# Attend phase, tensor engine: scheduling of the forward value products and the start-up sequence before the pair loop

A Trainium2 kernel in raw Bass, reviewed for correctness before it was run.

## The reference

~~~python
import numpy as np
import jax
import jax.numpy as jnp
def _softmax(x, axis=-1):
    return jax.nn.softmax(x, axis=axis)
def _gelu(x):
    return jax.nn.gelu(x, approximate=True)
def _silu(x):
    return jax.nn.silu(x)
def _sigmoid(x):
    return jax.nn.sigmoid(x)
def _layernorm(x, axis=-1, eps=1e-05):
    m = jnp.mean(x, axis=axis, keepdims=True)
    v = jnp.var(x, axis=axis, keepdims=True)
    return (x - m) / jnp.sqrt(v + eps)
def _scatter_add(tgt, idx, src, axis=0):
    return tgt.at[idx].add(src)
def _segment_sum(src, seg, n):
    return jax.ops.segment_sum(src, seg, n)
kernel_name = 'mk_audio_tower_d1_tok_audfeat256_r4_f00f58'
def setup_inputs(seed: int=0):
    np.random.seed(seed)
    _w = jnp.asarray
    def _rec_inputs():
        import jax
        import jax.numpy as jnp
        _rk = jax.random.key(seed)
        x = jax.random.uniform(jax.random.fold_in(_rk, 1), (8, 4, 750), jnp.float32, 0.0, 0.999986)
        return x
    x = _rec_inputs()
    def _L0_tok_setup():
        import jax, jax.numpy as jnp
        import numpy as np
        T = 8
        key = jax.random.key(seed)
        ks = jax.random.split(key, 9)
        bs, dims, L, d = (16, 4, 512, 64)
        x = jax.random.uniform(ks[0], (bs, dims, L), dtype=jnp.float32)
        s_in = 1.0 / np.sqrt(dims)
        s_d = 1.0 / np.sqrt(d)
        W1 = jax.random.uniform(ks[1], (d, dims), minval=-s_in, maxval=s_in, dtype=jnp.float32)
        b1 = jax.random.uniform(ks[2], (d,), minval=-s_in, maxval=s_in, dtype=jnp.float32)
        W2 = jax.random.uniform(ks[3], (d, d), minval=-s_d, maxval=s_d, dtype=jnp.float32)
        b2 = jax.random.uniform(ks[4], (d,), minval=-s_d, maxval=s_d, dtype=jnp.float32)
        W3 = jax.random.uniform(ks[5], (d, dims), minval=-s_in, maxval=s_in, dtype=jnp.float32)
        b3 = jax.random.uniform(ks[6], (d,), minval=-s_in, maxval=s_in, dtype=jnp.float32)
        W4 = jax.random.uniform(ks[7], (d, d), minval=-s_d, maxval=s_d, dtype=jnp.float32)
        b4 = jax.random.uniform(ks[8], (d,), minval=-s_d, maxval=s_d, dtype=jnp.float32)
        return dict(x=x, W1=W1, b1=b1, W2=W2, b2=b2, W3=W3, b3=b3, W4=W4, b4=b4)
    _L0_tok_all = _L0_tok_setup()
    _L0_tok_in = {k: v for k, v in _L0_tok_all.items() if k in ('W1', 'b1', 'W2', 'b2', 'W3', 'b3', 'W4', 'b4')}
    del _L0_tok_all
    def _L0_attn_setup():
        import jax, jax.numpy as jnp
        import numpy as np
        D_MODEL = 64
        N_HEAD = 8
        def _l1_scores(q, k):
            scale = 1.0 / np.sqrt(q.shape[-1]).astype(np.float32)
            q_sbhw = q.transpose(1, 0, 2, 3)
            def one_query(qs):
                return -jnp.sum(jnp.abs(qs[:, None, :, :] - k), axis=-1) * scale
            s = jax.lax.map(one_query, q_sbhw)
            return s.transpose(1, 0, 2, 3)
        key = jax.random.key(seed)
        ks = jax.random.split(key, 3)
        b, t = (4, 250)
        x = jax.random.normal(ks[0], (b, t, D_MODEL), jnp.float32)
        wqv_w = 0.005 * jax.random.normal(ks[1], (3 * N_HEAD * D_MODEL, D_MODEL), jnp.float32)
        wqv_b = jnp.zeros((3 * N_HEAD * D_MODEL,), jnp.float32)
        wk = 0.005 * jnp.ones((N_HEAD, D_MODEL), jnp.float32)
        fanin_w = 0.005 * jax.random.normal(ks[2], (D_MODEL, D_MODEL), jnp.float32)
        fanin_b = jnp.zeros((D_MODEL,), jnp.float32)
        return dict(x=x, wqv_w=wqv_w, wqv_b=wqv_b, wk=wk, fanin_w=fanin_w, fanin_b=fanin_b)
    _L0_attn_all = _L0_attn_setup()
    _L0_attn_in = {k: v for k, v in _L0_attn_all.items() if k in ('wqv_w', 'wqv_b', 'wk', 'fanin_w', 'fanin_b')}
    del _L0_attn_all
    def _L0_ffn_setup():
        import jax, jax.numpy as jnp
        import numpy as np
        B, S, D, H, E, K = (8, 2048, 64, 256, 8, 2)
        key = jax.random.key(seed)
        ks = jax.random.split(key, 7)
        s_in = 1.0 / np.sqrt(D)
        s_hid = 1.0 / np.sqrt(H)
        return {'x': jax.random.normal(ks[0], (B, S, D), dtype=jnp.float32), 'Wg': jax.random.uniform(ks[1], (E, D), jnp.float32, -s_in, s_in), 'bg': jax.random.uniform(ks[2], (E,), jnp.float32, -s_in, s_in), 'W1': jax.random.uniform(ks[3], (E, H, D), jnp.float32, -s_in, s_in), 'b1': jax.random.uniform(ks[4], (E, H), jnp.float32, -s_in, s_in), 'W2': jax.random.uniform(ks[5], (E, D, H), jnp.float32, -s_hid, s_hid), 'b2': jax.random.uniform(ks[6], (E, D), jnp.float32, -s_hid, s_hid)}
    _L0_ffn_all = _L0_ffn_setup()
    _L0_ffn_in = {k: v for k, v in _L0_ffn_all.items() if k in ('Wg', 'bg', 'W1', 'b1', 'W2', 'b2')}
    del _L0_ffn_all
    return {'x': x, 'L0_tok_W1': _L0_tok_in['W1'], 'L0_tok_b1': _L0_tok_in['b1'], 'L0_tok_W2': _L0_tok_in['W2'], 'L0_tok_b2': _L0_tok_in['b2'], 'L0_tok_W3': _L0_tok_in['W3'], 'L0_tok_b3': _L0_tok_in['b3'], 'L0_tok_W4': _L0_tok_in['W4'], 'L0_tok_b4': _L0_tok_in['b4'], 'L0_attn_wqv_w': _L0_attn_in['wqv_w'], 'L0_attn_wqv_b': _L0_attn_in['wqv_b'], 'L0_attn_wk': _L0_attn_in['wk'], 'L0_attn_fanin_w': _L0_attn_in['fanin_w'], 'L0_attn_fanin_b': _L0_attn_in['fanin_b'], 'L0_ffn_Wg': _L0_ffn_in['Wg'], 'L0_ffn_bg': _L0_ffn_in['bg'], 'L0_ffn_W1': _L0_ffn_in['W1'], 'L0_ffn_b1': _L0_ffn_in['b1'], 'L0_ffn_W2': _L0_ffn_in['W2'], 'L0_ffn_b2': _L0_ffn_in['b2']}
def reference(x, L0_tok_W1, L0_tok_b1, L0_tok_W2, L0_tok_b2, L0_tok_W3, L0_tok_b3, L0_tok_W4, L0_tok_b4, L0_attn_wqv_w, L0_attn_wqv_b, L0_attn_wk, L0_attn_fanin_w, L0_attn_fanin_b, L0_ffn_Wg, L0_ffn_bg, L0_ffn_W1, L0_ffn_b1, L0_ffn_W2, L0_ffn_b2):
    import jax
    import jax.numpy as jnp
    def _L0_tok_ref(x, W1, b1, W2, b2, W3, b3, W4, b4):
        import jax, jax.numpy as jnp
        import numpy as np
        T = 8
        a = jnp.einsum('bdl,od->blo', x, W1) + b1
        bs, L, d = a.shape
        zcol = jnp.zeros((bs, 1, d), a.dtype)
        shift_r = lambda v: jnp.concatenate([zcol, v[:, :-1]], axis=1)
        shift_l = lambda v: jnp.concatenate([v[:, 1:], zcol], axis=1)
        up = jnp.zeros_like(a)
        down = jnp.zeros_like(a)
        for _ in range(T):
            up = jax.nn.relu(a + shift_r(up) @ W2.T + b2)
            down = jax.nn.relu(a + shift_l(down) @ W2.T + b2)
        c = jnp.einsum('bdl,od->blo', x, W3) + b3
        miu = jax.nn.relu(c + (shift_r(up) @ W4.T + b4) + (shift_l(down) @ W4.T + b4))
        return miu
    def _L0_attn_ref(x, wqv_w, wqv_b, wk, fanin_w, fanin_b):
        import jax, jax.numpy as jnp
        import numpy as np
        D_MODEL = 64
        N_HEAD = 8
        def _l1_scores(q, k):
            scale = 1.0 / np.sqrt(q.shape[-1]).astype(np.float32)
            q_sbhw = q.transpose(1, 0, 2, 3)
            def one_query(qs):
                return -jnp.sum(jnp.abs(qs[:, None, :, :] - k), axis=-1) * scale
            s = jax.lax.map(one_query, q_sbhw)
            return s.transpose(1, 0, 2, 3)
        b, t, d = x.shape
        h = N_HEAD
        v = (x @ wqv_w.T + wqv_b).reshape(b, t, 3 * h, d)
        q, vf, vb = (v[:, :, :h], v[:, :, h:2 * h], v[:, :, 2 * h:])
        k = x[:, :, None, :] * wk[None, None]
        a = _l1_scores(q, k)
        a = jnp.concatenate([a, jnp.zeros((b, 1, t, h), a.dtype)], axis=1)
        a = jax.nn.softmax(a, axis=1)[:, :t]
        bf = jnp.einsum('bsdh,bshw->bdhw', a, vf)
        bb = jnp.einsum('bdsh,bshw->bdhw', a, vb)
        o = (bf + bb).sum(axis=2).reshape(b, t, d)
        y = o * jax.nn.sigmoid(1.702 * o)
        y = y @ fanin_w.T + fanin_b
        return x + y
    def _L0_ffn_ref(x, Wg, bg, W1, b1, W2, b2):
        import jax, jax.numpy as jnp
        import numpy as np
        B, S, D, H, E, K = (8, 2048, 64, 256, 8, 2)
        gate_scores = jnp.einsum('bsd,ed->bse', x, Wg) + bg
        topk_scores, topk_idx = jax.lax.top_k(gate_scores, K)
        topk_probs = jax.nn.softmax(topk_scores, axis=-1)
        combine = jnp.sum(topk_probs[..., None] * jax.nn.one_hot(topk_idx, E, dtype=x.dtype), axis=-2)
        out = jnp.zeros_like(x)
        for e in range(E):
            h = jax.nn.relu(jnp.einsum('bsd,hd->bsh', x, W1[e]) + b1[e])
            y = jnp.einsum('bsh,dh->bsd', h, W2[e]) + b2[e]
            out = out + combine[..., e:e + 1] * y
        return out
    h = _L0_tok_ref(x, L0_tok_W1, L0_tok_b1, L0_tok_W2, L0_tok_b2, L0_tok_W3, L0_tok_b3, L0_tok_W4, L0_tok_b4)
    h = h + _L0_attn_ref(_layernorm(h, axis=-1), L0_attn_wqv_w, L0_attn_wqv_b, L0_attn_wk, L0_attn_fanin_w, L0_attn_fanin_b)
    h = h + _L0_ffn_ref(_layernorm(h, axis=-1), L0_ffn_Wg, L0_ffn_bg, L0_ffn_W1, L0_ffn_b1, L0_ffn_W2, L0_ffn_b2)
    return h
_drawn_inputs = setup_inputs
def setup_inputs(seed=0):
    import zlib
    import numpy as np
    out = dict(_drawn_inputs(seed))
    spreads = {'L0_attn_wqv_b': (0.0, 0.8),
     'L0_attn_wk': (0.004999999888241291, 0.6),
     'L0_attn_fanin_b': (0.0, 0.1)}
    factors = {'L0_attn_wqv_w': 8.0, 'L0_attn_fanin_w': 7.112, 'L0_ffn_b1': 4.009, 'L0_ffn_b2': 3.09}
    for name, (base, spread) in spreads.items():
        noise = np.random.default_rng([zlib.crc32(name.encode()), seed]).standard_normal(out[name].shape)
        drawn = base * np.exp(spread * noise) if base else spread * noise
        out[name] = jnp.asarray(drawn.astype(out[name].dtype))
    for name, factor in factors.items():
        out[name] = (out[name] * factor).astype(out[name].dtype)
    return out
~~~

## The kernel before

This version passed the check below.

Parts that the change does not touch are left out, as marked.

~~~python
import concourse.bass as bass
from concourse import mybir
from contextlib import ExitStack
F32 = mybir.dt.float32
BF16 = mybir.dt.bfloat16
ALU = mybir.AluOpType
ACT = mybir.ActivationFunctionType
AX = mybir.AxisListType
B, DIMS, L, D = 8, 4, 750, 64
TOK = B * L
ROUNDS = 8
HALF = L // 2
CH = 125
NC = TOK // CH
NH = 8
HP = NH // 2
NE, HID = 8, 256
EPS = 1e-5
HALF_NH = NH // 2
ROWS = 16
NT = -(-HALF // ROWS)
LROWS = HALF - ROWS * (NT - 1)
GROUP = 8
NG = NT // GROUP
NBLK = -(-L // 32)
LBLK = L - 32 * (NBLK - 1)
RING = 6
ACT_NUM, ACT_DEN = 7, 16
WIN = 2 * ROWS + ROWS - 1
TINY = 2.0 ** -60
TC = B * HALF
EC = 500
NQC = TC // EC
NCC = TC // CH
SUB = EC // CH
PRODUCTS = ((0, 0), (0, 1), (1, 0), (1, 1), (0, 2), (2, 0))
LOW = -3.0e38
# ... lines 38 to 44 left out
def build(nc, A, out):
    scratch_qk = nc.dram_tensor("scratch_qk", (B * HP, 128, L), F32, kind="Internal").ap()
    scratch_ks = nc.dram_tensor("scratch_ks", (NH * 3, TOK), BF16, kind="Internal").ap()
    scratch_x = nc.dram_tensor("scratch_x", (128, B, HALF), F32, kind="Internal").ap()
    scratch_v = nc.dram_tensor("scratch_v", (TOK, 2 * NH * D), F32, kind="Internal").ap()
    whole = ExitStack()
    with whole:
        def sbuf(ctx, name, shape, dt=F32):
            return ctx.enter_context(nc.sbuf_tensor(name, shape, dt))
        def psum(ctx, name, shape):
            return ctx.enter_context(nc.psum_tensor(name, shape, F32))
        def semaphore(ctx, name):
            return ctx.enter_context(nc.semaphore(name))
# ... lines 58 to 64 left out
def phase_tokens(nc, A, sbuf, psum, semaphore, hx, oacc, window, select, scratch_x, scratch_qk, scratch_ks, scratch_v):
    with ExitStack() as ctx:
# ... lines 67 to 86 left out
        weights = semaphore(ctx, "weights")
        w_split = semaphore(ctx, "w_split")
        signs_made = semaphore(ctx, "signs_made")
        with ExitStack() as inner:
# ... lines 91 to 95 left out
            loaded = semaphore(inner, "loaded")
            zeroed = semaphore(inner, "zeroed")
            cleared = semaphore(inner, "cleared")
            summed = semaphore(inner, "summed")
            kept_act = semaphore(inner, "kept_act")
            kept_vec = semaphore(inner, "kept_vec")
            mixed = semaphore(inner, "mixed")
            h_act = semaphore(inner, "h_act")
            h_vec = semaphore(inner, "h_vec")
            chain = semaphore(inner, "chain_a")
            NLOAD = 6
            NWB = 9
# ... lines 108 to 258 left out
        with ExitStack() as inner:
# ... lines 260 to 275 left out
            mean_sum = semaphore(inner, "mean_sum")
            var_sum = semaphore(inner, "var_sum")
            cen_made = semaphore(inner, "cen_made")
            sq_made = semaphore(inner, "sq_made")
            std_made = semaphore(inner, "std_made")
            rstd_made = semaphore(inner, "rstd_made")
            spread_made = semaphore(inner, "spread_made")
            eps_set = semaphore(inner, "eps_set")
            x_made = semaphore(inner, "x_made")
            x_first = semaphore(inner, "x_first")
            x_left = semaphore(inner, "x_left")
            x_second = semaphore(inner, "x_second")
            x_third = semaphore(inner, "x_third")
            signed = semaphore(inner, "signed")
            signed_kept = semaphore(inner, "signed_kept")
            zero_set = semaphore(inner, "zero_set")
            ks_sum = semaphore(inner, "ks_sum")
            ks_kept = semaphore(inner, "ks_kept")
            part = semaphore(inner, "part")
            q_sum = semaphore(inner, "q_sum")
            q_made = semaphore(inner, "q_made")
            v_sum = semaphore(inner, "v_sum")
            v_made = semaphore(inner, "v_made")
            xs_stored = semaphore(inner, "xs_stored")
            ks_stored = semaphore(inner, "ks_stored")
            q_stored = [semaphore(inner, f"q_stored{k}") for k in range(len(qs))]
            v_stored = [semaphore(inner, f"v_stored{k}") for k in range(len(vs))]
            NQS, NVS = len(qs), len(vs)
            PARTS = HALF // CH
            NVC = B * PARTS
# ... lines 306 to 317 left out
            with nc.Block() as block:
                @block.sync
                def _(sp):
# ... lines 321 to 324 left out
                    for b in range(B):
# ... lines 326 to 333 left out
                        if b in (3, 5, 7):
                            k = (b - 3) // 2
                            sp.wait_ge(part, (1, 3, 5)[k])
                            for a in range(2):
                                sp.dma_start(rows_ks[k, a], kparts[k][NH * a:NH * a + NH, :]
# ... lines 339 to 424 left out
                def _(pool):
# ... lines 426 to 431 left out
                    pool.wait_ge(ks_kept, NQC)
                    pool.tensor_copy(kparts[0][:, :], ks32[:, :]).then_inc(part, 1)
                    pool.wait_ge(part, 1)
                    pool.tensor_tensor(ks32[:, :], ks32[:, :], kparts[0][:, :], ALU.subtract).then_inc(part, 1)
                    pool.wait_ge(part, 2)
                    pool.tensor_copy(kparts[1][:, :], ks32[:, :]).then_inc(part, 1)
                    pool.wait_ge(part, 3)
                    pool.tensor_tensor(ks32[:, :], ks32[:, :], kparts[1][:, :], ALU.subtract).then_inc(part, 1)
                    pool.wait_ge(part, 4)
                    pool.tensor_copy(kparts[2][:, :], ks32[:, :]).then_inc(part, 1)
                @block.scalar
                def _(act):
# ... lines 444 to 482 left out
                        act.activation(ks32[:, cols(c)], ks_bank(c), ACT.Identity, bias=bqs[:, :]).then_inc(ks_kept, 1)
                    for b in range(1, B):
                        q(b)
                @block.vector
                def _(vec):
                    def center(c):
                        vec.wait_ge(mean_sum, c + 1)
                        vec.tensor_tensor(cen[:, cols(c)], ht[:, cols(c)], mean_bank(c), ALU.subtract).then_inc(cen_made, 1)
                    def invert(c):
                        vec.wait_ge(std_made, c + 1)
                        vec.reciprocal(rstd[:, SUB * c:SUB * c + SUB, :], std[:, SUB * c:SUB * c + SUB, :]).then_inc(rstd_made, 1)
                    def normal(c):
                        vec.wait_ge(spread_made, c + 1)
                        vec.tensor_tensor(xt[:, cols(c)], cen[:, cols(c)], spread_bank(c), ALU.mult).then_inc(x_made, 1)
                    def rest(c):
                        vec.wait_ge(x_first, c + 1)
                        vec.tensor_tensor(sq[:, cols(c)], xt[:, cols(c)], xp[0][:, cols(c)], ALU.subtract).then_inc(x_left, 1)
                    def third(c):
                        vec.wait_ge(x_second, c + 1)
                        vec.tensor_tensor(xp[2][:, cols(c)], sq[:, cols(c)], xp[1][:, cols(c)], ALU.subtract).then_inc(x_third, 1)
                    for c in range(NQC + 6):
                        if c < NQC:
                            center(c)
                        if 0 <= c - 2 < NQC:
                            invert(c - 2)
                        if 0 <= c - 3 < NQC:
                            normal(c - 3)
                        if 0 <= c - 5 < NQC:
                            rest(c - 5)
                        if 0 <= c - 6 < NQC:
                            third(c - 6)
                    for c in range(NVC):
                        if c >= NVS:
                            vec.wait_ge(v_stored[c % NVS], 16 * (c // NVS))
                        for f in range(2):
                            vec.wait_ge(v_sum, 2 * c + f + 1)
                            vec.tensor_tensor(vs[c % NVS][:, :, f * 512:(f + 1) * 512], pv[f][0:CH, :, :],
                                              bv[0:CH, f * 512:(f + 1) * 512].unsqueeze(1).to_broadcast([CH, 2, 512]),
                                              ALU.add).then_inc(v_made, 1)
def phase_attend(nc, sbuf, psum, semaphore, oacc, window, select, scratch_x, scratch_qk, scratch_ks, scratch_v):
    with ExitStack() as ctx:
        ring = sbuf(ctx, "ring", [128, RING, HALF_NH, L])
        qx = [sbuf(ctx, f"qx{k}", [128, HALF_NH, L]) for k in range(2)]
        xs = [sbuf(ctx, f"xs{k}", [128, 2, HALF]) for k in range(2)]
        ksum = [sbuf(ctx, f"ksum{k}", [128, L], BF16) for k in range(2)]
        vb = [sbuf(ctx, f"vb{k}", [128, NT, D]) for k in range(2)]
        vf = [sbuf(ctx, f"vf{k}", [128, NBLK, D]) for k in range(2)]
        ex = [sbuf(ctx, f"ex{k}", [128, 32 * NBLK]) for k in range(2)]
        ext = [sbuf(ctx, f"ext{k}", [128, NBLK, 2, GROUP, ROWS]) for k in range(2)]
        zsum = sbuf(ctx, "zsum", [128, 2])
        rz = sbuf(ctx, "rz", [128, 2])
        zero = ext[1][0:8, :, :, :, :].rearrange("p k h t r -> p (k h t r)")
        sc = [psum(ctx, f"sc{k}", [128, 2, 512]) for k in range(2)]
        acc = [psum(ctx, f"acc{k}", [128, 512]) for k in range(2)]
        kept = psum(ctx, "kept", [128, 2, 512])
        vset = semaphore(ctx, "vset")
        turn_c = semaphore(ctx, "turn_c")
        pair_in = [semaphore(ctx, f"pair_in{k}") for k in range(2)]
        halves_made = semaphore(ctx, "halves_made")
        made_vec = semaphore(ctx, "made_vec")
        made_act = semaphore(ctx, "made_act")
        ring_free = semaphore(ctx, "ring_free")
        sums_made = semaphore(ctx, "sums_made")
        bank_set = semaphore(ctx, "bank_set")
        ex_made = semaphore(ctx, "ex_made")
        z_made = semaphore(ctx, "z_made")
        rz_made = semaphore(ctx, "rz_made")
        a_made = semaphore(ctx, "a_made")
        ext_made = semaphore(ctx, "ext_made")
        group_done = semaphore(ctx, "group_done")
        o_kept = semaphore(ctx, "o_kept")
        NPAIR = 2 * B
        NLOADS = 2 + 4 + 4 * HALF_NH + 2 * HALF_NH
        NA = made_before(HALF, True)
        NV = HALF - NA
        EXP_AT, FILL_AT, Z_AT, RZ_AT, A_AT, EXT_AT, KEEP_AT = 6, 8, 9, 10, 12, 14, 15
        BACK_AT, FORWARD_AT = 2, 5
        def rows(t):
            return LROWS if t == NT - 1 else ROWS
        def at(place, i, t):
            return i == min(place, rows(t) - 1)
        def flat(buf):
            return buf.rearrange("p j c -> p (j c)")
        with nc.Block() as block:
            @block.sync
            def _(sp):
                sp.sem_inc(group_done, NG)
                sp.sem_inc(ex_made, 1)
                sp.sem_inc(a_made, 1)
                sp.sem_inc(o_kept, 1)
                sp.wait_ge(vset, 1)
                with sp.Fori(0, B) as b:
                    for g in range(2):
                        n = b * 2 + g
                        sp.wait_ge(group_done, n * NG + 1)
                        sp.sem_inc(turn_c, 1)
                        sp.dma_start(ksum[g][0:3 * HALF_NH, :], scratch_ks[3 * HALF_NH * g:3 * HALF_NH * (g + 1),
                                                               bass.ds(b * L, L)]).then_inc(pair_in[g], 16)
                        sp.dma_start(xs[g][:, 0, :], scratch_x[:, bass.ds(b, 1), :].rearrange("p o c -> p (o c)")).then_inc(pair_in[g], 16)
                        for dup in range(2):
                            for k in range(2):
                                sp.dma_start(qx[g][64 * dup:64 * dup + 64, k:HALF_NH:2, :],
                                             scratch_qk[bass.ds(n * 2, 2), 64 * k:64 * k + 64, :]
                                             .rearrange("o p c -> p o c")).then_inc(pair_in[g], 16)
                        for j in range(HALF_NH):
                            head = HALF_NH * g + j
                            cols = slice(NH * D + head * D, NH * D + head * D + D)
                            for h in range(2):
                                p0 = 32 * j + ROWS * h
                                sp.dma_start(vb[g][p0:p0 + ROWS, 0:NT - 1, :],
                                             scratch_v[bass.ds(b * L + h * HALF, ROWS * (NT - 1)), cols]
                                             .rearrange("(t p) d -> p t d", p=ROWS)).then_inc(pair_in[g], 16)
                                sp.dma_start(vb[g][p0:p0 + LROWS, NT - 1, :],
                                             scratch_v[bass.ds(b * L + (h * HALF + ROWS * (NT - 1)), LROWS),
                                                       cols]).then_inc(pair_in[g], 16)
                        for j in range(HALF_NH):
                            head = HALF_NH * g + j
                            cols = slice(head * D, head * D + D)
                            sp.dma_start(vf[g][32 * j:32 * j + 32, 0:NBLK - 1, :],
                                         scratch_v[bass.ds(b * L, 32 * (NBLK - 1)), cols]
                                         .rearrange("(t p) d -> p t d", p=32)).then_inc(pair_in[g], 16)
                            sp.dma_start(vf[g][32 * j:32 * j + LBLK, NBLK - 1, :],
                                         scratch_v[bass.ds(b * L + 32 * (NBLK - 1), LBLK), cols]).then_inc(pair_in[g], 16)
                sp.wait_ge(group_done, NPAIR * NG + 1)
                sp.sem_inc(pair_in[0], 16 * NLOADS)
            @block.tensor
            def _(pe):
                def back(T, g, t, b):
                    pe.wait_ge(a_made, T + 3)
                    if t == 0:
                        pe.wait_ge(o_kept, b * 2 + (g + 1))
                    for u in range(4):
                        h, w0 = u // 2, 32 * (u % 2)
                        pe.matmul(acc[g][32 * u:32 * u + 32, 0:HALF], vb[g][:, t, w0:w0 + 32],
                                  ex[t % 2][:, h * HALF:(h + 1) * HALF],
                                  start=(t == 0), stop=False, skip_group_check=True)
                def forward(T, g, q, part, parts):
                    if part == 0:
                        pe.wait_ge(ext_made, T + 2)
                    cols = min(GROUP * ROWS, HALF - q * GROUP * ROWS)
                    buf = ext[(NG * g + q) % 2]
                    for k in range(part * NBLK // parts, (part + 1) * NBLK // parts):
                        for u in range(4):
                            h, w0 = u // 2, 32 * (u % 2)
                            mm = pe.matmul(acc[g][32 * u:32 * u + 32, GROUP * ROWS * q:GROUP * ROWS * q + cols],
                                           vf[g][:, k, w0:w0 + 32],
                                           buf[:, k, h, :, :].rearrange("p t r -> p (t r)")[:, 0:cols],
                                           start=False, stop=(q == NG - 1 and k == NBLK - 1), skip_group_check=True)
                    if part == parts - 1:
                        mm.then_inc(group_done, 1)
                def sums(g, b):
                    pe.wait_ge(pair_in[g], b * (16 * NLOADS) + 16 * NLOADS)
                    for h in range(2):
                        for j in range(HALF_NH):
                            mm = pe.matmul(kept[32 * j:32 * j + 32, h, 0:HALF], select[:, 32 * j:32 * j + 32],
                                           ksum[g][:, h * HALF:(h + 1) * HALF], start=True, stop=True)
                    mm.then_inc(sums_made, 1)
                def tile(n, g, t, b):
                    T = n * NT + t
                    bank = sc[t % 2]
                    pe.wait_ge(bank_set, T + 1)
                    if t == NT - 1:
                        pe.wait_ge(bank_set, (n + 1) * NT)
                        sums(1 - g, b + g)
                    for i in range(rows(t)):
                        k = ROWS * t + i
                        if on_scalar(k):
                            pe.wait_ge(made_act, n * NA + made_before(k + 1, True))
                        else:
                            pe.wait_ge(made_vec, n * NV + made_before(k + 1, False))
                        slot = (HALF * g + k) % RING
                        for h in range(2):
                            for j in range(HALF_NH):
                                mm = pe.matmul(bank[32 * j:32 * j + 32, h, 0:HALF],
                                               window[:, HALF_NH * g + j, ROWS - 1 - i:3 * ROWS - 1 - i],
                                               ring[:, slot, j, h * HALF:(h + 1) * HALF],
                                               start=False, stop=(i == rows(t) - 1), skip_group_check=True)
                        mm.then_inc(ring_free, 1)
                        if i == BACK_AT:
                            if t >= 2:
                                back(T - 2, g, t - 2, b)
                            else:
                                back(T - 2, 1 - g, NT - 2 + t, b)
                        if i == FORWARD_AT and t % GROUP:
                            part = t % GROUP - 1
                            if t >= GROUP:
                                forward(n * NT + (t // GROUP * GROUP - 1), g, t // GROUP - 1, part, GROUP - 1)
                            else:
                                forward(n * NT - 1, 1 - g, NG - 1, part, GROUP - 1)
                pe.wait_ge(vset, 1)
                pe.matmul(acc[1][:, 0:HALF], zero[:, 0:128], zero[:, 0:HALF], start=True, stop=False, skip_group_check=True)
                for h in range(2):
                    mm = pe.matmul(sc[1][:, h, 0:HALF], zero[:, 0:128], zero[:, 0:HALF], start=True, stop=True)
                mm.then_inc(ring_free, RING)
                sums(0, 0)
                with pe.Fori(0, B) as b:
                    for g in range(2):
                        for t in range(NT):
                            tile(b * 2 + g, g, t, b)
                back(NPAIR * NT - 2, 1, NT - 2, B)
                back(NPAIR * NT - 1, 1, NT - 1, B)
                forward(NPAIR * NT - 1, 1, NG - 1, 0, 1)
            @block.scalar
            def _(act):
                def finish(par, done):
                    act.wait_ge(ring_free, done)
                    act.activation(ex[par][:, 0:L].rearrange("p (h c) -> p h c", h=2), sc[par][:, :, 0:HALF],
                                   ACT.Exp, scale=-2.0 / D ** 0.5,
                                   accum_out=zsum[:, par:par + 1]).then_inc(ex_made, 1)
                def pair(b, g):
                    n = b * 2 + g
                    act.wait_ge(pair_in[g], b * (16 * NLOADS) + 16 * NLOADS)
                    act.mul(xs[g][:, 1, :], xs[g][:, 0, :], -0.5).then_inc(halves_made, 1)
                    act.wait_ge(halves_made, n + 1)
                    for t in range(NT):
                        for i in range(rows(t)):
                            k = ROWS * t + i
                            if on_scalar(k):
                                act.wait_ge(ring_free, n * HALF + (k + 1))
                                act.activation(flat(ring[:, (HALF * g + k) % RING, :, :]), flat(qx[g][:, :, :]), ACT.Abs,
                                               bias=xs[g][:, 1, k:k + 1], scale=0.5).then_inc(made_act, 1)
                            if at(EXP_AT, i, t):
                                finish((t + 1) % 2, n * HALF + (ROWS * t + RING))
                with act.Fori(0, B) as b:
                    pair(b, 0)
                    pair(b, 1)
                act.wait_ge(ring_free, NPAIR * HALF + RING)
                finish((NT - 1) % 2, NPAIR * HALF + RING)
            @block.vector
            def _(vec):
                def fill(n, par, pair, tiles):
                    vec.wait_ge(sums_made, n + pair)
                    vec.wait_ge(ex_made, n * NT + tiles)
                    vec.tensor_copy(sc[par][:, :, 0:HALF], kept[:, :, 0:HALF]).then_inc(bank_set, 1)
                def add_one(T, par):
                    vec.wait_ge(ex_made, T + 3)
                    vec.tensor_scalar(rz[:, par:par + 1], zsum[:, par:par + 1], 1.0, None, ALU.add).then_inc(z_made, 1)
                def invert(T, par):
                    vec.wait_ge(z_made, T + 2)
                    vec.reciprocal(rz[:, par:par + 1], rz[:, par:par + 1]).then_inc(rz_made, 1)
                def scale(T, par):
                    vec.wait_ge(rz_made, T + 2)
                    vec.tensor_scalar(ex[par][:, 0:L], ex[par][:, 0:L], rz[:, par:par + 1], None,
                                      ALU.mult).then_inc(a_made, 1)
                def turn(T, n, g, t):
                    vec.wait_ge(a_made, T + 3)
                    if t % GROUP == 0:
                        vec.wait_ge(group_done, n * NG + (t // GROUP + 3))
                    vec.transpose(ext[(NG * g + t // GROUP) % 2][:, :, :, t % GROUP, :],
                                  ex[t % 2][:, :]).then_inc(ext_made, 1)
                def keep(n, g, slot):
                    vec.wait_ge(group_done, n * NG + 4)
                    mine = oacc[:, bass.ds(slot, 1), :].rearrange("p o c -> p (o c)")
                    if g == 0:
                        vec.tensor_copy(mine, acc[g][:, 0:HALF]).then_inc(o_kept, 1)
                    else:
                        vec.tensor_tensor(mine, mine, acc[g][:, 0:HALF], ALU.add).then_inc(o_kept, 1)
                vec.memset(ex[0][:, :], 0.0)
                vec.memset(ex[1][:, :], 0.0)
                vec.memset(ext[1][:, :, :, :, :], 0.0)
                vec.memset(ksum[0][:, :], 0.0)
                vec.memset(ksum[1][:, :], 0.0)
                vec.memset(vb[0][:, NT - 1, :], 0.0)
                vec.memset(vf[0][:, NBLK - 1, :], 0.0)
                vec.memset(vb[1][:, :, :], 0.0)
                vec.memset(oacc[:, 0, :], 0.0)
                vec.memset(vf[1][:, :, :], 0.0).then_inc(vset, 1)
                vec.wait_ge(vset, 1)
                def pair(b, g):
                    n = b * 2 + g
                    vec.wait_ge(pair_in[g], b * (16 * NLOADS) + 16 * NLOADS)
                    vec.wait_ge(halves_made, n + 1)
                    for t in range(NT):
                        T = n * NT + (t - 1)
                        par = (t + 1) % 2
                        for i in range(rows(t)):
                            k = ROWS * t + i
                            if not on_scalar(k):
                                vec.wait_ge(ring_free, n * HALF + (k + 1))
                                vec.tensor_scalar(flat(ring[:, (HALF * g + k) % RING, :, :]), flat(qx[g][:, :, :]),
                                                  xs[g][:, 0, k:k + 1], xs[g][:, 1, k:k + 1], ALU.max, ALU.add).then_inc(made_vec, 1)
                            if at(FILL_AT, i, t):
                                fill(n, (t + 1) % 2, 2 if t == NT - 1 else 1, t + 2)
                            if at(Z_AT, i, t):
                                add_one(T, par)
                            if at(RZ_AT, i, t):
                                invert(T, par)
                            if at(A_AT, i, t):
                                scale(T, par)
                            if at(EXT_AT, i, t):
                                if t:
                                    turn(T, n, g, t - 1)
                                else:
                                    turn(T, n, 1 - g, NT - 1)
                            if t == GROUP and at(KEEP_AT, i, t):
                                keep(n, 1 - g, b + g)
                fill(0, 0, 1, 1)
                with vec.Fori(0, B) as b:
                    pair(b, 0)
                    pair(b, 1)
                T = NPAIR * NT - 1
                add_one(T, 1)
                invert(T, 1)
                scale(T, 1)
                turn(T, NPAIR, 1, NT - 1)
                keep(NPAIR, 1, B)
def phase_feed(nc, A, out, sbuf, psum, semaphore, hx, oacc):
    with ExitStack() as ctx:
        h2 = sbuf(ctx, "h2", [128, TC])
        xt = sbuf(ctx, "xt_d", [128, TC])
        xp = [sbuf(ctx, f"xp_d{k}", [128, TC], BF16) for k in range(3)]
        w1t = sbuf(ctx, "w1t", [128, 2 * NE * 128])
        w1p = [sbuf(ctx, f"w1p{k}", [128, 2 * NE * 128], BF16) for k in range(3)]
        b1c = sbuf(ctx, "b1c", [128, 2 * NE])
        w2t = sbuf(ctx, "w2t", [128, NE, 2, D])
        b2c = sbuf(ctx, "b2c", [128, NE])
        pick32 = sbuf(ctx, "pick32", [128, NE, 128])
        pick = sbuf(ctx, "pick", [128, NE, 128], BF16)
        ident = sbuf(ctx, "ident_d", [128, 128])
        cp = sbuf(ctx, "cp", [128, TC], BF16)
        comb = sbuf(ctx, "comb", [CH, NCC, 2, NE])
        w_first = semaphore(ctx, "w_first")
        w_gate = semaphore(ctx, "w_gate")
        w_expert = semaphore(ctx, "w_expert")
        w_down = semaphore(ctx, "w_down")
        w1_split = semaphore(ctx, "w1_split")
        def cols(c):
            return slice(c * EC, (c + 1) * EC)
        with ExitStack() as inner:
            sg = sbuf(inner, "sg", [128, TC])
            cen = sbuf(inner, "cen_d", [128, TC])
            sq = sbuf(inner, "sq_d", [128, TC])
            crest = cen[0:2 * NE, :]
            std = sbuf(inner, "std_d", [CH, NCC, 2])
            rstd = sbuf(inner, "rstd_d", [CH, NCC, 2])
            eps = sbuf(inner, "eps_d", [128, 1])
            hsum = sbuf(inner, "hsum_d", [128, 2])
            fant = sbuf(inner, "fant", [128, 128])
# ... lines 821 to 837 left out
            sg_made = semaphore(inner, "sg_made")
            g_made = semaphore(inner, "g_made")
            y_sum = semaphore(inner, "y_sum")
            h_made = semaphore(inner, "h_made")
            mean_sum = semaphore(inner, "mean_sum_d")
            var_sum = semaphore(inner, "var_sum_d")
            cen_made = semaphore(inner, "cen_made_d")
            sq_made = semaphore(inner, "sq_made_d")
            std_made = semaphore(inner, "std_made_d")
            rstd_made = semaphore(inner, "rstd_made_d")
            spread_made = semaphore(inner, "spread_made_d")
            eps_set = semaphore(inner, "eps_set_d")
            x_made = semaphore(inner, "x_made_d")
            x_first = semaphore(inner, "x_first_d")
            x_left = semaphore(inner, "x_left_d")
            x_second = semaphore(inner, "x_second_d")
            x_third = semaphore(inner, "x_third_d")
            gate_sum = semaphore(inner, "gate_sum")
            chain = semaphore(inner, "chain_d")
            shifted = semaphore(inner, "shifted")
            gexp = semaphore(inner, "gexp")
            combined = semaphore(inner, "combined")
            c_turned = semaphore(inner, "c_turned")
            c_first = semaphore(inner, "c_first")
            c_left = semaphore(inner, "c_left")
            c_second = semaphore(inner, "c_second")
            c_third = semaphore(inner, "c_third")
            c_zero = semaphore(inner, "c_zero")
# ... lines 866 to 870 left out
            cb = [sbuf(inner, f"cb{k}", [128, EC]) for k in range(2)]
            part = [sbuf(inner, f"part{k}", [128, EC]) for k in range(2)]
            acc = [sbuf(inner, f"sum{k}", [128, EC]) for k in range(2)]
            res = [sbuf(inner, f"res{k}", [CH, EC // CH, 2, D]) for k in range(2)]
            pu, pd, pc = (py, pm), pw, pg
            up = semaphore(inner, "up")
            relu_made = semaphore(inner, "relu_made")
            down = semaphore(inner, "down")
            c_sum = semaphore(inner, "c_sum")
            c_kept = semaphore(inner, "c_kept")
            c_used = semaphore(inner, "c_used")
            y_added = semaphore(inner, "y_added")
            y_turned = semaphore(inner, "y_turned")
            y_kept = semaphore(inner, "y_kept")
            res_out = [semaphore(inner, f"res_out{k}") for k in range(2)]
            NP = NE // 2
            NI = NQC * NP
# ... lines 888 to 890 left out
            with nc.Block() as block:
# ... lines 892 to 930 left out
                def _(pe):
# ... lines 932 to 978 left out
                    def turn_shares():
                        pe.wait_ge(combined, 1)
                        for c in range(NCC):
                            k = c % SUB
                            if k == 0 and c >= 4 * SUB:
                                pe.wait_ge(c_left, c // SUB - 3)
                            mm = pe.transpose(turn_bank(c // SUB)[:, k * CH:(k + 1) * CH],
# ... lines 986 to 1006 left out
                    def shares(n):
# ... lines 1008 to 1011 left out
                        for a in range(2):
                            if 2 * n + a >= 2:
                                pe.wait_ge(c_kept, 2 * n + a - 1)
                            if n % NP == 1 and n > NP and a == 0:
                                pe.wait_ge(y_kept, n // NP)
                            pe.matmul(pc[:, a, 0:EC], pick[:, first + a, :], cp[:, cols(c)], start=True, stop=True).then_inc(c_sum, 1)
# ... lines 1018 to 1038 left out
                    for n in range(NI):
# ... lines 1040 to 1042 left out
                        downs(n)
                        if n % NP == 0 and n:
                            turns(n // NP - 1)
                    turns(NQC - 1)
                @block.scalar
                def _(act):
# ... lines 1049 to 1104 left out
                    for n in range(NI):
# ... lines 1106 to 1108 left out
                        keep(n)
                        if n % NP == 0 and n:
                            emit(n // NP - 1)
                    emit(NQC - 1)
                @block.vector
                def _(vec):
# ... lines 1115 to 1193 left out
                    for n in range(NI):
                        c, first = n // NP, n % NP * 2
                        for a in range(2):
# ... lines 1197 to 1200 left out
                            if i >= 2:
                                vec.wait_ge(y_added, i - 1)
                            vec.scalar_tensor_tensor(part[a][:, :], pd[:, a, 0:EC], b2c[:, e:e + 1], cb[a][:, :],
                                                     ALU.add, ALU.mult).then_inc(c_used, 1)
                            vec.wait_ge(c_used, i + 1)
                            if e == 0:
                                if c >= 2:
                                    vec.wait_ge(y_turned, c - 1)
                                x = vec.tensor_tensor(acc[c % 2][:, :], part[a][:, :], h2[:, cols(c)], ALU.add)
                            else:
                                vec.wait_ge(y_added, i)
                                x = vec.tensor_tensor(acc[c % 2][:, :], acc[c % 2][:, :], part[a][:, :], ALU.add)
                            x.then_inc(y_added, 1)
def arrange(inputs):
# ... lines 1215 to 1263 left out
def kernel(**inputs):
# ... lines 1265 to 1269 left out
    for name, a in arrange(inputs).items():
        a = np.ascontiguousarray(a)
        arrays[f"in_{name}"] = a
        aps[name] = nc.dram_tensor(f"in_{name}", a.shape, F32, kind="ExternalInput").ap()
    out = nc.dram_tensor("out_h", (B, L, D), F32, kind="ExternalOutput").ap()
# ... lines 1275 to 1278 left out
~~~

## The change

The forward product of each group of eight tiles is issued as one run of matmuls at the second tile of the next group, instead of being cut into seven parts over seven tiles. This removes the part bookkeeping and raises `group_done` earlier, so that the loads for a later pair can start sooner. The tensor engine's start-up is shortened too: it goes straight to the zero products that open `acc[1]` and `sc[1]`, and it takes its first ordering against the other engines from the load semaphore in `sums(0, 0)`.

~~~diff
--- before.py
+++ after.py
@@ -615,22 +615,20 @@
                         h, w0 = u // 2, 32 * (u % 2)
                         pe.matmul(acc[g][32 * u:32 * u + 32, 0:HALF], vb[g][:, t, w0:w0 + 32],
                                   ex[t % 2][:, h * HALF:(h + 1) * HALF],
                                   start=(t == 0), stop=False, skip_group_check=True)
-                def forward(T, g, q, part, parts):
-                    if part == 0:
-                        pe.wait_ge(ext_made, T + 2)
+                def forward(T, g, q):
+                    pe.wait_ge(ext_made, T + 2)
                     cols = min(GROUP * ROWS, HALF - q * GROUP * ROWS)
                     buf = ext[(NG * g + q) % 2]
-                    for k in range(part * NBLK // parts, (part + 1) * NBLK // parts):
+                    for k in range(NBLK):
                         for u in range(4):
                             h, w0 = u // 2, 32 * (u % 2)
                             mm = pe.matmul(acc[g][32 * u:32 * u + 32, GROUP * ROWS * q:GROUP * ROWS * q + cols],
                                            vf[g][:, k, w0:w0 + 32],
                                            buf[:, k, h, :, :].rearrange("p t r -> p (t r)")[:, 0:cols],
                                            start=False, stop=(q == NG - 1 and k == NBLK - 1), skip_group_check=True)
-                    if part == parts - 1:
-                        mm.then_inc(group_done, 1)
+                    mm.then_inc(group_done, 1)
                 def sums(g, b):
                     pe.wait_ge(pair_in[g], b * (16 * NLOADS) + 16 * NLOADS)
                     for h in range(2):
                         for j in range(HALF_NH):
@@ -662,15 +660,13 @@
                             if t >= 2:
                                 back(T - 2, g, t - 2, b)
                             else:
                                 back(T - 2, 1 - g, NT - 2 + t, b)
-                        if i == FORWARD_AT and t % GROUP:
-                            part = t % GROUP - 1
+                        if i == FORWARD_AT and t % GROUP == 1:
                             if t >= GROUP:
-                                forward(n * NT + (t // GROUP * GROUP - 1), g, t // GROUP - 1, part, GROUP - 1)
+                                forward(n * NT + (t // GROUP * GROUP - 1), g, t // GROUP - 1)
                             else:
-                                forward(n * NT - 1, 1 - g, NG - 1, part, GROUP - 1)
-                pe.wait_ge(vset, 1)
+                                forward(n * NT - 1, 1 - g, NG - 1)
                 pe.matmul(acc[1][:, 0:HALF], zero[:, 0:128], zero[:, 0:HALF], start=True, stop=False, skip_group_check=True)
                 for h in range(2):
                     mm = pe.matmul(sc[1][:, h, 0:HALF], zero[:, 0:128], zero[:, 0:HALF], start=True, stop=True)
                 mm.then_inc(ring_free, RING)
@@ -680,9 +676,9 @@
                         for t in range(NT):
                             tile(b * 2 + g, g, t, b)
                 back(NPAIR * NT - 2, 1, NT - 2, B)
                 back(NPAIR * NT - 1, 1, NT - 1, B)
-                forward(NPAIR * NT - 1, 1, NG - 1, 0, 1)
+                forward(NPAIR * NT - 1, 1, NG - 1)
             @block.scalar
             def _(act):
                 def finish(par, done):
                     act.wait_ge(ring_free, done)
~~~

## The check

The check is the build for the chip, then a run in the instruction-level simulator with its race detector on. The run must end, and the outputs must be finite and agree with the reference within bounds. The ways it can end:

A. it passes
B. a data race: two accesses to the same memory (SBUF, PSUM or DRAM) that nothing orders, a PSUM bank conflict among them
C. a semaphore race: a wait that different increments can meet, or an increment or clear that is not ordered with a wait and can change what the wait sees
D. deadlock or hang: instructions wait on each other for ever, whether the build finds the cycle, the simulator stops, or the run times out
E. NaN or inf turns up in an output or on the way
F. wrong values: finite, but they differ from the reference by more than the check allows
G. a read of memory that was never written or still holds another tile's data, or an access out of bounds
H. the build refuses the kernel: no space, an operand or instruction that the hardware rules do not allow, or a check of the builder such as low-precision accumulation
I. the chip stops the program with an error

## The review, before the run

The numbers are HALF = 375, ROWS = 16, NT = 24, LROWS = 7, GROUP = 8, NG = 3, NBLK = 24, RING = 6 and NLOADS = 30. Let G = 3n + q count the groups.

**Forward as one run**
- **Wait on `ext_made`.** Part 0 already sat at `t % GROUP == 1`, `i == FORWARD_AT`, with the same `T + 2`. The turn it needs is issued in the tile before, at `EXT_AT`. No new wait cycle appears.
- **Count of `group_done`.** There is still one increment per group. Sync adds 3, and the dummy group −1 adds the first, so the value is G + 5 after group G.
- **`ext` reuse.** `turn` waits `n * NG + (t // GROUP + 3)` = G + 3, which means group G − 2, the previous user of that buffer, is finished. Safe.
- **`acc` evacuation.** `keep` waits 3n + 4, which is group 3n − 1. The last two `back` calls of that pair come at tiles 0 and 1 with `i == 2`, before the forward at tile 1 with `i == 5`. The accumulation is complete, and the next `start=True` on that bank waits on `o_kept`. Safe.
- **Earlier reloads.** Sync waits `n * NG + 1` before refilling set `g`, which is the last group of pair n − 2. That now comes at tile 1 of pair n − 1 instead of tile 7.
  - By then the tensor engine has passed every `made_act` and `made_vec` wait of pair n − 2, so the reads of `qx` and `xs` are over.
  - Its own reads of `vb`, `vf` and `ksum` precede the increment in program order. Safe.
- **`pair_in`.** All three waiters have passed the old threshold before the next 480 begins. The last release at 49 is group 44, in pair 15, well before `sums(0, 8)`.

**Start-up**

`zero` is not a tensor of its own. It is `ext[1][0:8, ...]` flattened. Its only initial writer is the vector engine: `vec.memset(ext[1][:, :, :, :, :], 0.0)`. That is the third memset, and completion is published through `vset` on the last memset.

The first readers are `pe.matmul(acc[1][:, 0:HALF], zero[:, 0:128], zero[:, 0:HALF], ...)` and the two products into `sc[1]`. The line that ordered them, `pe.wait_ge(vset, 1)`, is gone. These matmuls are now the first instructions of the tensor engine in this block.

An indirect order does exist later. Sync waits `vset`, then loads, and `sums(0, 0)` waits `pair_in[0]` at 480. That covers `ksum`, `vb`, `vf` and every later use of `ex` and `ext`. It stands after the zero products, so it cannot order them.

The memset lies inside the same block, so a barrier at block entry does not help either. The vector engine first clears two 768-element buffers, about 0.8 µs each at one element per cycle and 0.96 GHz. The tensor engine will very likely read before the memset reaches `ext[1]`. The eight partitions by 375 columns are read with no path to or from the write. The Trainium skill's architecture overview says that engines run their own streams and meet only through semaphores, so this is a plain race.

**What the values would do.** Stale finite bytes would mostly wash out. The dummy group multiplies by `vb[1]` and `vf[1]`, which are zero, `oacc` slot 0 appears to be a dummy, and pair 1 opens `acc[1]` with `start=True`. A comparison of outputs alone might therefore pass. If the bytes were never written they hold NaN. Whether the previous phase wrote that address cannot be seen in the excerpt, so E and G keep some weight.

**Other points**
- Shapes, `cols` and `start`/`stop` flags are unchanged, so the build should accept the kernel.
- `ring_free` still gets RING from the last zero product, so no engine is left without its first credit.
- The later write of `ext[1]` by `turn` is ordered behind the zero products through `ring_free`, `ex_made` and the scaling chain.

The place that deserves the least trust is the pair of zero products against the memset of `ext[1]`.

Chances: A 0.03, B 0.81, C 0.02, D 0.01, E 0.06, F 0.01, G 0.05, H 0.005, I 0.005.

Forecast: B

## The result

The version read memory that it had not written, or went out of bounds.

~~~text
RuntimeError: Attempt to read data for sbuf tensor ext1 (id: 73) accessed memory that's uninitialized
~~~

## The repair

A later version passed the same check. Against the failing version:

~~~diff
--- before.py
+++ after.py
@@ -660,18 +660,19 @@
                             if t >= 2:
                                 back(T - 2, g, t - 2, b)
                             else:
                                 back(T - 2, 1 - g, NT - 2 + t, b)
                         if i == FORWARD_AT and t % GROUP == 1:
                             if t >= GROUP:
                                 forward(n * NT + (t // GROUP * GROUP - 1), g, t // GROUP - 1)
                             else:
                                 forward(n * NT - 1, 1 - g, NG - 1)
+                pe.wait_ge(vset, 1)
                 pe.matmul(acc[1][:, 0:HALF], zero[:, 0:128], zero[:, 0:HALF], start=True, stop=False, skip_group_check=True)
                 for h in range(2):
                     mm = pe.matmul(sc[1][:, h, 0:HALF], zero[:, 0:128], zero[:, 0:HALF], start=True, stop=True)
                 mm.then_inc(ring_free, RING)
                 sums(0, 0)
                 with pe.Fori(0, B) as b:
                     for g in range(2):
                         for t in range(NT):
                             tile(b * 2 + g, g, t, b)
~~~

## Why

**The fault.** The deleted line is `pe.wait_ge(vset, 1)`, which stood just before the first zero product in the tensor engine's start-up. It was the only line that put the tensor engine's first reads of `ext[1]` after the write that fills it.

The buffer is hidden behind another name. `zero = ext[1][0:8, :, :, :, :].rearrange("p k h t r -> p (k h t r)")` is a view of `ext[1]`, and the line `f"ext{k}"` gives that tensor the name `ext1`. The tool reports the same name: "sbuf tensor ext1 (id: 73)".

**The order of events**
- On the vector engine, in code order, come `vec.memset(ex[0][:, :], 0.0)`, `vec.memset(ex[1][:, :], 0.0)` and then `vec.memset(ext[1][:, :, :, :, :], 0.0)`. Completion is announced only by the last memset, `vec.memset(vf[1][:, :, :], 0.0).then_inc(vset, 1)`.
- On the tensor engine, the definitions of `back`, `forward`, `sums` and `tile` issue nothing. The first instruction is now `pe.matmul(acc[1][:, 0:HALF], zero[:, 0:128], zero[:, 0:HALF], ...)`, with no wait in front of it.
- Each of the first two memsets covers 32 × 24 = 768 elements per partition. The vector engine has both to do before it touches `ext[1]`, while the tensor engine has nothing to do first. The read comes first and finds bytes that nothing has written.

The next wait on the tensor engine is in `sums(0, 0)`, on `pair_in[0]`. Sync issues those loads after its own `sp.wait_ge(vset, 1)`, so this wait does order what follows. It stands after all three zero products and cannot help them.

The later reads of `ext[1]`, in `forward`, are not at fault. Each waits on `ext_made`, which the vector engine raises from `turn`, after its memsets and its own `vec.wait_ge(vset, 1)`.

**The repair.** It adds one line, `pe.wait_ge(vset, 1)`, back where it was. The wait is met only when the last memset has completed, and the memset of `ext[1]` stands earlier in that same stream. This is a real ordering of write before read, so it cures the fault and does not merely silence the check.

The repair's only change is that line, and the version with it passed. The other half of the change is therefore cleared by a run: `forward` issued as one stretch at `t % GROUP == 1`, the earlier `group_done`, and the earlier reloads have nothing to do with the failure.

**Not settled.** The message names neither the engine nor the instruction. That the reader is a zero product follows from the code, since the three zero products are the only reads of `ext1` without an order. The run shows that the simulator counted the bytes as unwritten. Whether the race detector would also have reported the pair, had the read been let through, is not run.

## On a chip

The hazard is real on a chip: the Trainium skill's architecture overview says engines run in parallel and meet only through semaphores, so the zero products could multiply whatever bytes `ext[1]` held. By the code shown, the junk would go to `acc[1]` and `sc[1]` for the dummy pair, whose result lands in slot 0 of `oacc`, while real pairs reopen `acc[1]` with `start=(t == 0)`. Whether any output would change is not run, and it depends on lines of the feed phase that are left out above.

## The review in hindsight

The review found the cause in full: the deleted wait, the alias `zero` of `ext[1]`, the memset that no longer precedes the read, and why `sums(0, 0)` comes too late. It chose another letter, B at 0.81, and gave G 0.05.

Calling it "a plain race" was right; the step that went wrong is taking that as the way the check would end, after "The tensor engine will very likely read before the memset reaches `ext[1]`". That sentence already says that the read very likely comes before the first write of the tensor. In a simulator that fills unwritten memory with NaN and objects to reading it, that order is an uninitialised read, found at the read itself.

The review set this aside with "Whether the previous phase wrote that address cannot be seen in the excerpt, so E and G keep some weight". Putting B at 0.81 gives most weight to leftovers at the address counting as written, or to the race being reported before the read, and the review argued for neither. The code gave more reason for G, whose wording also covers memory that "still holds another tile's data": `ext` is allocated afresh for this phase by `sbuf(ctx, f"ext{k}", ...)`, and nothing in the phase writes `ext[1]` before its memset.

Its clearance of the `forward` restructuring is borne out by the repaired version passing.

## What to carry to other kernels

When a change removes a wait at start-up, list the first read of every buffer on that engine, follow views back to their tensor (`zero` was `ext[1]`), and find the semaphore that puts the initial memset before it. A later wait that covers the same memset does not protect instructions issued ahead of it. When such a read has lost its order, ask which side comes first: if the read precedes the tensor's first write, the check can stop at an unwritten read and not at a race.
